# A change to a kernel

A Trainium2 kernel in Tile for eight cores. Each change is traced through the code before it is run; then its result is given, and at the end why.

## The inputs

From the reference program:

~~~python
kernel_name = 'mk_sandwich_d1_jaxref_r8_e312d3'
~~~

The reference program's inputs, by name, type and shape, before any split over the cores:

~~~text
L0_attn_x: bfloat16 [16, 256, 128]
L0_attn_W_qkv: bfloat16 [128, 384]
L0_attn_b_qkv: bfloat16 [384]
L0_attn_W_out: bfloat16 [128, 128]
L0_attn_b_out: bfloat16 [128]
L0_ffn_Wfc_s: bfloat16 [128, 512]
L0_ffn_bfc_s: bfloat16 [512]
L0_ffn_Wproj_s: bfloat16 [512, 128]
L0_ffn_bproj_s: bfloat16 [128]
L0_ffn_Wr: bfloat16 [128, 8]
L0_ffn_Wfc: bfloat16 [8, 128, 512]
L0_ffn_bfc: bfloat16 [8, 512]
L0_ffn_Wproj: bfloat16 [8, 512, 128]
L0_ffn_bproj: bfloat16 [8, 128]
~~~

## The kernel

This version passes the check below.

~~~python
import math
import concourse.bass as bass
import concourse.tile as tile
from concourse import mybir
from concourse.kernels.custom_comms.operand import get_peer_info
from concourse.libnrt import PhysicalAddress, logical_to_physical_core_id
F32 = mybir.dt.float32
F16 = mybir.dt.float16
BF16 = mybir.dt.bfloat16
U32 = mybir.dt.uint32
ALU = mybir.AluOpType
ACT = mybir.ActivationFunctionType
P = 128
D = 128
NB = 2
NT = 4
H = 16
NE = 8
C = 4
HID = C * P
SCALE = 8 ** -0.5
CH = 64
def input_shard_spec():
    return {"L0_attn_x": (("core_a", "core_b", "hbm"), None, None)}
def kernel(tc, ins, outs):
    nc = tc.nc
    out = outs[0]
    x = ins["L0_attn_x"]
    with (
        tc.sbuf_pool(name="const", bufs=1) as cp,
        tc.sbuf_pool(name="wts", bufs=1) as wp,
        tc.sbuf_pool(name="act", bufs=1) as ap,
        tc.sbuf_pool(name="work", bufs=3) as wk,
        tc.psum_pool(name="ph", bufs=2) as ph,
        tc.psum_pool(name="pa", bufs=2) as pa,
        tc.psum_pool(name="py", bufs=2) as py,
    ):
        nc.scalar.preload_act_table_set("natural_log_exp_and_others")
        x_sb = ap.tile([P, NB, 2, D], BF16, name="x_sb")
        xr = x[:, :, :].rearrange("b (p j) d -> b p j d", j=2)
        wqkv = wp.tile([P, 3 * D], BF16, name="wqkv")
        brow = wp.tile([P, 3 * D], BF16, name="brow")
        borow = wp.tile([P, D], BF16, name="borow")
        nc.sync.dma_start(out=x_sb[:, 0, :, :], in_=xr[0])
        nc.scalar.dma_start(out=wqkv[:], in_=ins["L0_attn_W_qkv"][:, :])
        nc.sync.dma_start(out=x_sb[:, 1, :, :], in_=xr[1])
        def zero(t, eng=None):
            (eng or nc.vector).memset(t.bitcast(F32), 0.0)
        onesr = cp.tile([P, P], F16, name="onesr")
        zero(onesr[:])
        nc.vector.memset(onesr[0:1, :], 1.0)
        onesf = cp.tile([1, P], F32, name="onesf")
        nc.gpsimd.memset(onesf[:], 1.0)
        epsd = cp.tile([1, H * 2], F32, name="epsd")
        nc.gpsimd.memset(epsd[:], 1e-6)
        ident = cp.tile([P, P], F16, name="ident")
        zero(ident[:])
        zero(brow[:])
        hblk = cp.tile([P, H], F32, name="hblk")
        nc.vector.memset(hblk[:], 1.0)
        mask01 = cp.tile([P, CH], F16, name="mask01")
        nc.vector.memset(mask01[:], 1.0)
        negm = cp.tile([P, 8, CH], BF16, name="negm")
        zero(negm[:])
        zero(borow[:])
        zrow = cp.tile([1, HID], BF16, name="zrow")
        zero(zrow[:])
        nc.scalar.dma_start(out=brow[0:1, :], in_=ins["L0_attn_b_qkv"][None, :])
        wout = wp.tile([P, D], BF16, name="wout")
        nc.sync.dma_start(out=wout[:], in_=ins["L0_attn_W_out"][:, :])
        nc.sync.dma_start(out=borow[0:1, :], in_=ins["L0_attn_b_out"][None, :])
        wrr = wp.tile([P, 2, NE], BF16, name="wrr")
        nc.sync.dma_start(out=wrr[:, 0, :], in_=ins["L0_ffn_Wr"][:, :])
        nc.sync.dma_start(out=wrr[:, 1, :], in_=ins["L0_ffn_Wr"][P - 1:P, :].broadcast_to([P, NE]))
        wraw = wp.tile([P, 9, HID], BF16, name="wraw")
        wlast = wp.tile([P, 9, HID], BF16, name="wlast")
        wfc = [wp.tile([P, HID], F16, name=f"wfc{e}") for e in range(9)]
        wpj = wp.tile([P, 9, C, D], BF16, name="wpj")
        bpj = wp.tile([P, D], BF16, name="bpj")
        zero(bpj[:])
        L = P - 1
        nc.sync.dma_start(out=wlast[L:P, :, :], in_=zrow[:].unsqueeze(1).broadcast_to([1, 9, HID]))
        nc.sync.dma_start(out=wraw[L:P, 1:9, :], in_=ins["L0_ffn_bfc"][None, :, :])
        nc.sync.dma_start(out=wraw[L:P, 0, :], in_=ins["L0_ffn_bfc_s"][None, :])
        for lo, hi in ((0, 2), (2, 5), (5, 8)):
            n = hi - lo
            nc.sync.dma_start(out=wraw[0:L, lo + 1:hi + 1, :], in_=ins["L0_ffn_Wfc"][lo:hi, 0:L, :].rearrange("e k h -> k e h"))
            nc.sync.dma_start(out=wlast[0:L, lo + 1:hi + 1, :],
                              in_=ins["L0_ffn_Wfc"][lo:hi, L:P, :].rearrange("e k h -> k e h").broadcast_to([L, n, HID]))
            nc.sync.dma_start(out=wpj[:, lo + 1:hi + 1, :, :],
                              in_=ins["L0_ffn_Wproj"][lo:hi, :, :].rearrange("e (p c) d -> p e c d", c=C))
        nc.sync.dma_start(out=wraw[0:L, 0, :], in_=ins["L0_ffn_Wfc_s"][0:L, :])
        nc.sync.dma_start(out=wlast[0:L, 0, :], in_=ins["L0_ffn_Wfc_s"][L:P, :].broadcast_to([L, HID]))
        nc.sync.dma_start(out=wpj[:, 0, :, :], in_=ins["L0_ffn_Wproj_s"][:, :].rearrange("(p c) d -> p c d", c=C))
        nc.sync.dma_start(out=bpj[1:9, :], in_=ins["L0_ffn_bproj"][:, :])
        nc.sync.dma_start(out=bpj[0:1, :], in_=ins["L0_ffn_bproj_s"][None, :])
        nc.gpsimd.affine_select(out=ident[:], in_=ident[:], compare_op=ALU.not_equal, fill=1.0, base=0,
                                pattern=[[-1, P]], channel_multiplier=1)
        epsc = cp.tile([P, 1], F32, name="epsc")
        nc.vector.memset(epsc[:], 1e-5)
        lnc = cp.tile([P, 1], F32, name="lnc")
        nc.vector.memset(lnc[:], math.log(2.0 / D))
        for c in range(2):
            sl = slice(c * CH, (c + 1) * CH)
            nc.gpsimd.affine_select(out=negm[sl, :, :], in_=negm[sl, :, :], compare_op=ALU.is_ge, fill=-1.0e30, base=0,
                                    pattern=[[0, 8], [1, CH]], channel_multiplier=-1)
        nc.gpsimd.affine_select(out=hblk[:], in_=hblk[:], compare_op=ALU.is_ge, fill=0.0, base=0,
                                pattern=[[-8, H]], channel_multiplier=1)
        nc.gpsimd.affine_select(out=hblk[:], in_=hblk[:], compare_op=ALU.is_ge, fill=0.0, base=7,
                                pattern=[[8, H]], channel_multiplier=-1)
        for c in range(2):
            sl = slice(c * CH, (c + 1) * CH)
            nc.gpsimd.affine_select(out=mask01[sl, :], in_=mask01[sl, :], compare_op=ALU.is_ge, fill=0.0, base=0,
                                    pattern=[[1, CH]], channel_multiplier=-1)
        hsel = cp.tile([P, 4], F32, name="hsel")
        identb = cp.tile([P, P], BF16, name="identb")
        vflat = [ap.tile([P, 2 * H * 2 * 9], F16, name=f"vblk{b}") for b in range(NB)]
        vblk = [v[:].rearrange("p (i h c e) -> p i h c e", i=2, h=H, c=2) for v in vflat]
        for b in range(NB):
            zero(vflat[b][:])
            for c in range(2):
                nc.gpsimd.memset(vblk[b][c * CH:(c + 1) * CH, :, :, c, 8:9], 1.0)
        iota8 = cp.tile([P, NE], F32, name="iota8")
        nc.gpsimd.iota(iota8[:], pattern=[[1, NE]], base=0, channel_multiplier=0,
                       allow_small_or_imprecise_dtypes=True)
        pm = cp.tile([P, 2, 2], F32, name="pm")
        nc.gpsimd.memset(pm[:, 0, :], 0.5)
        nc.gpsimd.memset(pm[:, 1, :], -0.5)
        neghalf = cp.tile([P, NT], F32, name="neghalf")
        nc.gpsimd.memset(neghalf[:], -0.5)
        gate = [ap.tile([P, 2, 9], F32, name=f"gate{b}") for b in range(NB)]
        gh = [ap.tile([P, 2, P], F16, name=f"gh{b}") for b in range(NB)]
        for b in range(NB):
            nc.gpsimd.memset(gate[b][:], 1.0)
            zero(gh[b][:], nc.gpsimd)
        def rsqrt_pool(dst, var):
            ve = wk.tile([P, 2], F32, name="ve")
            n = var.shape[1]
            nc.vector.tensor_scalar(out=ve[:, 0:n], in0=var, scalar1=1e-5, scalar2=None, op0=ALU.add)
            nc.gpsimd.tensor_tensor(out=dst, in0=ve[:, 0:n], in1=neghalf[:, 0:n], op=ALU.pow)
        def rsqrt_act(dst, var):
            n = var.shape[1]
            lnv = wk.tile([P, 2], F32, name="lnv")
            nc.scalar.activation(lnv[:, 0:n], var, ACT.Ln, bias=epsc[:])
            nc.scalar.activation(dst, lnv[:, 0:n], ACT.Exp, scale=-0.5)
        wqs = cp.tile([P, D], F16, name="wqs")
        bqs = cp.tile([P, D], F16, name="bqs")
        def scale_wq():
            nc.vector.tensor_scalar(out=wqs[:], in0=wqkv[:, 0:D], scalar1=SCALE, scalar2=None, op0=ALU.mult)
        def scale_bq():
            nc.vector.tensor_scalar(out=bqs[:], in0=brow[:, 0:D], scalar1=SCALE, scalar2=None, op0=ALU.mult)
        x1 = [[ap.tile([P, D], F32, name=f"x1_{b}{i}") for i in range(2)] for b in range(NB)]
        xf = [[ap.tile([P, D], F16, name=f"xf{b}{i}") for i in range(2)] for b in range(NB)]
        for b in range(NB):
            for i in range(2):
                nc.vector.memset(xf[b][i][:, D - 1:D], 1.0)
        xfT = [ap.tile([P, 2 * P], F16, name=f"xfT{b}") for b in range(NB)]
        acc = [[ap.tile([P, D], F32, name=f"acc{b}{i}") for i in range(2)] for b in range(NB)]
        out0 = ap.tile([P, 2, D], BF16, name="out0")
        out1 = ap.tile([P, 2, D], BF16, name="out1")
        wr = wp.tile([P, NE], F16, name="wr")
        S = [dict() for _ in range(NB)]
        def gather(cc, sem, dst, src):
            for arm in tc.SwitchCoreId([mybir.EngineType.Pool]):
                rank = arm.logical % 8
                first = arm.logical - rank
                at = [PhysicalAddress.from_phys(logical_to_physical_core_id(first + r, arm.node_id_4), node_id=arm.node_id_4)
                      for r in range(8)]
                if rank == 0:
                    cc.wait_entry_barrier(synchronizes=[dst[:]])
                    arrivals = sum(bin(get_peer_info(at[r], at[0]).peer_dma_mask).count("1") for r in range(1, 8))
                    cc.wait_inc(sem, arrivals, acquire=[dst[:]])
                else:
                    to = get_peer_info(at[rank], at[0])
                    cc.remote_dma(dst[:, rank, :], src, remote_sem=sem, pid=to.peer_pid, routing_id=to.peer_routing_id,
                                  dma_engine_mask=to.peer_dma_mask)
        hgs = {}
        ones2 = onesr[:].unsqueeze(1).broadcast_to([P, 2, P])
        def warm(n, pool, tag):
            w = pool.tile([P, 4, P], F32, name=tag)
            for _ in range(n):
                nc.tensor.matmul(w[:], lhsT=onesr[:], rhs=onesr[:].unsqueeze(1).broadcast_to([P, 4, P]), start=True, stop=True)
        def warm_s(b, n):
            for _ in range(n):
                nc.tensor.matmul(S[b]["ko"][:, 288:512], lhsT=onesr[:], rhs=ones2[:, :, 0:112], start=False, stop=True, skip_group_check=True)
        def warm_o(b, n):
            for _ in range(n):
                nc.tensor.matmul(S[b]["ko"][:, 0:256], lhsT=onesr[:], rhs=ones2, start=True, stop=True, skip_group_check=True)
        def ln1_bn(b, i):
            if i == 0:
                S[b]["mv"] = wk.tile([P, 2, 2], F32, name="mv")
                S[b]["rs"] = wk.tile([P, 2], F32, name="rs")
                S[b]["st1"] = [wk.tile([P, 6], F32, name="st", bufs=8) for _ in range(2)]
            nc.vector.bn_stats(out=S[b]["st1"][i][:], in_=x_sb[:, b, i, :])
        def ln1_fin(b):
            for i in range(2):
                nc.vector.bn_aggr(out=S[b]["mv"][:, i, :], in_=S[b]["st1"][i][:])
            rsqrt_act(S[b]["rs"][:], S[b]["mv"][:, :, 1])
        def ln1_apply(b):
            mv, rs = S[b]["mv"], S[b]["rs"]
            xn = wk.tile([P, 2, D], F16, name="xn", bufs=2)
            if b == 0:
                S[1]["tp2"] = S[0]["tp2"] = pa.tile([P, NB, 2, P], F16, name="a")
            tp = S[b]["tp2"][:, b, :, :]
            for i in range(2):
                nc.vector.tensor_scalar(out=xn[:, i, :], in0=x_sb[:, b, i, :], scalar1=mv[:, i, 0:1], scalar2=rs[:, i:i + 1],
                                        op0=ALU.subtract, op1=ALU.mult)
                nc.tensor.transpose(tp[:, i, :], xn[:, i, :], ident[:])
            S[b]["tp"] = tp
        def xnt(b, copy):
            xnT = wk.tile([P, 256], F16, name="xnT", bufs=2)
            copy(xnT[:].rearrange("k (p j) -> k j p", j=2), S[b]["tp"])
            S[b]["xnT"] = xnT
        def q_bias(b, q_ps, k_ps, one_bank):
            nc.tensor.matmul(k_ps, lhsT=brow[:, D:2 * D], rhs=ones2, start=True, stop=False, skip_group_check=True)
            nc.tensor.matmul(q_ps, lhsT=bqs[:], rhs=ones2, start=not one_bank, stop=False, skip_group_check=True)
            S[b]["qk"] = [q_ps, k_ps]
        def v_bias(b, v_ps):
            nc.tensor.matmul(v_ps[:], lhsT=onesr[:], rhs=brow[:, 2 * D:3 * D].unsqueeze(1).broadcast_to([P, 2, D]),
                             start=True, stop=False, skip_group_check=True)
            S[b]["v"] = v_ps
        def qk(b):
            xnT, qk_ps = S[b]["xnT"], S[b]["qk"]
            nc.tensor.matmul(qk_ps[0], lhsT=wqs[:], rhs=xnT[:], start=False, stop=True, skip_group_check=True)
            nc.tensor.matmul(qk_ps[1], lhsT=wqkv[:, D:2 * D], rhs=xnT[:], start=False, stop=True, skip_group_check=True)
        def expj(b, j):
            ee = wk.tile([P, 256], F16, name="eej", bufs=2)
            nc.scalar.activation(ee[:], S[b]["qk"][j], ACT.Exp)
            S[b].setdefault("ee", {})[j] = ee[:]
        def expf(b, both):
            ee = wk.tile([P, 2, 256], F16, name="ee", bufs=1)
            nc.scalar.activation(ee[:], both, ACT.Exp)
            S[b]["ee"] = [ee[:, j, :] for j in range(2)]
            S[b]["eef"] = ee[:]
        def vmm(b):
            xnT, v_ps = S[b]["xnT"], S[b]["v"]
            for i in range(2):
                nc.tensor.matmul(v_ps[:, i, :], lhsT=xnT[:, i * P:(i + 1) * P], rhs=wqkv[:, 2 * D:3 * D],
                                 start=False, stop=True, skip_group_check=True)
        def vev(b, c, copy):
            sl = slice(c * CH, (c + 1) * CH)
            copy(vblk[b][sl, :, :, c, 0:8], S[b]["v"][sl, :, :].rearrange("p i (h e) -> p i h e", h=H))
        def ee_min(ee):
            nc.vector.tensor_scalar(out=ee, in0=ee, scalar1=1.0, scalar2=1e-4, op0=ALU.min, op1=ALU.add)
        def feat(b, j):
            nm = "qk"[j] + "T"
            dst = ap.tile([P, 256], F16, name=f"{nm}{b}")
            S[b][nm] = dst
            nc.vector.scalar_tensor_tensor(out=dst[:], in0=S[b]["qk"][j], scalar=1.0001, in1=S[b]["ee"][j],
                                           op0=ALU.add, op1=ALU.max)
        def qx_new(b):
            S[b]["qx"] = ap.tile([P, 4, 256], F16, name=f"qx{b}")
        def qxa(b, j):
            nc.scalar.activation(S[b]["qx"][:, j, :], S[b]["qT"][:], ACT.Copy, scale=hsel[:, j:j + 1])
        def qxv(b, j):
            nc.vector.tensor_scalar(out=S[b]["qx"][:, j, :], in0=S[b]["qT"][:], scalar1=hsel[:, j:j + 1], scalar2=None, op0=ALU.mult)
        def kt(b, pool, tag):
            ko = pool.tile([P, 512], F32, name=tag)
            S[b]["ko"] = ko
            S[b]["o"] = ko[:, 0:288].rearrange("p (h c e) -> p h c e", h=H, c=2)
            ktp = ko[:, 384:512].bitcast(F16).rearrange("p (i n) -> p i n", i=2)
            for i in range(2):
                nc.tensor.transpose(ktp[:, i, :], S[b]["kT"][:, i * P:(i + 1) * P], ident[:])
            S[b]["ktp"] = ktp
        def ktev(b):
            ktok = ap.tile([P, 2, P], F16, name=f"ktok{b}")
            nc.vector.tensor_copy(ktok[:], S[b]["ktp"])
            S[b]["ktok"] = ktok
        def sc_new(b):
            s0 = ph.tile([P, 2, 2, 4, CH], F32, name="h")
            s1 = ph.tile([P, 2, 2, 4, CH], F32, name="h")
            S[b]["s"] = [s0[:, 0, :, :, :], s0[:, 1, :, :, :], s1[:, 0, :, :, :], s1[:, 1, :, :, :]]
            pt = lambda n, i: wk.tile([P, i, 4, CH], F16, name=f"PT{n}", bufs=2)
            w = [pt(r, 2) for r in (0, 2, 3)]
            S[b]["PT"] = {0: w[0], 2: w[1], 3: w[2]}
            S[b]["PT1"] = [pt(f"1{i}", 1) for i in range(2)]
        def sc_mask(b, rs=(2, 3, 1)):
            for r in rs:
                nc.tensor.matmul(S[b]["s"][r], lhsT=identb[:], rhs=negm[:], start=True, stop=False, skip_group_check=True)
        def sc(b):
            kT, qx, sps = S[b]["kT"], S[b]["qx"], S[b]["s"]
            for i in range(2):
                for c in range(2):
                    for r in range(4):
                        t0 = i * P + c * CH
                        nc.tensor.matmul(sps[r][c * CH:(c + 1) * CH, i, :, :],
                                         lhsT=kT[32 * r:32 * r + 32, t0:t0 + CH],
                                         rhs=qx[32 * r:32 * r + 32, :, t0:t0 + CH],
                                         start=(r == 0 and i == 0), stop=(i == 1), skip_group_check=True)
        def relu_r(b, r):
            nc.scalar.activation(S[b]["PT"][r][:], S[b]["s"][r], ACT.Relu)
        def relu_i(b, i, eng):
            dst, src = S[b]["PT1"][i][:, 0, :, :], S[b]["s"][1][:, i, :, :]
            if eng is nc.scalar:
                nc.scalar.activation(dst, src, ACT.Relu)
            else:
                nc.vector.tensor_scalar(out=dst, in0=src, scalar1=0.0, scalar2=None, op0=ALU.max)
        def maskv(b):
            nc.vector.tensor_tensor(out=S[b]["PT"][0][:], in0=S[b]["s"][0],
                                    in1=mask01[:].unsqueeze(1).unsqueeze(1).broadcast_to([P, 2, 4, CH]), op=ALU.mult)
        def states(b):
            ktok = S[b]["ktok"]
            st_ps = py.tile([P, 3, H, 9], F32, name="y")
            plan = [[(0, 0)], [(0, 0), (0, 1)], [(0, 0), (0, 1), (1, 0)]]
            for g, parts in enumerate(plan):
                for n, (i, c) in enumerate(parts):
                    nc.tensor.matmul(st_ps[:, g, :, :], lhsT=ktok[:, i, :], rhs=vblk[b][:, i, :, c, :],
                                     start=(n == 0), stop=(n == len(parts) - 1), skip_group_check=True)
            S[b]["st"] = st_ps
        def stm(b):
            t = wk.tile([P, 3, H, 9], F16, name="stm")
            nc.vector.tensor_tensor(out=t[:], in0=S[b]["st"][:],
                                    in1=hblk[:].unsqueeze(1).unsqueeze(3).broadcast_to([P, 3, H, 9]), op=ALU.mult)
            S[b]["stm"] = t
        def ao(b, groups, first=False):
            o_ps = S[b]["o"]
            seen = [not first] * 2
            for r, tiles in groups:
                for i in tiles:
                    for h in range(4):
                        pt = S[b]["PT1"][i][:, 0, h, :] if r == 1 else S[b]["PT"][r][:, i, h, :]
                        nc.tensor.matmul(o_ps[i * CH:(i + 1) * CH, 4 * r + h, :, :], lhsT=pt, rhs=vblk[b][:, i, 4 * r + h, :, :],
                                         start=not seen[i], stop=False, skip_group_check=True)
                        seen[i] = True
        def ao_eps(b):
            nc.tensor.matmul(S[b]["o"][:, :, :, 8], lhsT=onesf[:], rhs=epsd[:].rearrange("p (h c) -> p h c", c=2), start=False,
                             stop=False, skip_group_check=True)
        def ao_states(b):
            qT, st, o_ps = S[b]["qT"], S[b]["stm"], S[b]["o"]
            for i in range(2):
                for c in range(2):
                    g = 2 * i + c
                    if g == 0:
                        continue
                    nc.tensor.matmul(o_ps[i * CH:(i + 1) * CH, :, c, :], lhsT=qT[:, g * CH:(g + 1) * CH], rhs=st[:, g - 1, :, :],
                                     start=False, stop=(c == 1), skip_group_check=True)
        def nrm1(b):
            S[b]["rec"] = wk.tile([P, H, 2], F32, name="rec")
            nc.vector.reciprocal(out=S[b]["rec"][:], in_=S[b]["o"][:, :, :, 8])
        def nrm2(b):
            o_sb = wk.tile([P, 2, H, 8], F16, name="o_sb")
            nc.vector.tensor_tensor(out=o_sb[:].rearrange("p c h e -> p h c e"), in0=S[b]["o"][:, :, :, 0:8],
                                    in1=S[b]["rec"][:].unsqueeze(3).broadcast_to([P, H, 2, 8]), op=ALU.mult)
            S[b]["osb"] = o_sb
        def tpo(b):
            o_sb = S[b]["osb"]
            tp = S[b]["ktp"]
            for c in range(2):
                nc.tensor.transpose(tp[:, c, :], o_sb[:, c, :, :].rearrange("p h e -> p (h e)"), ident[:])
            S[b]["tpo"] = tp
        def yp_bias(b):
            y_ps = pa.tile([P, 2, D], F32, name="a")
            nc.tensor.matmul(y_ps[:], lhsT=onesr[:], rhs=borow[:].unsqueeze(1).broadcast_to([P, 2, D]), start=True, stop=False,
                             skip_group_check=True)
            S[b]["yp"] = y_ps
        def ot(b, copy):
            oT = wk.tile([P, 2, 2, CH], F16, name="oT")
            copy(oT[:].rearrange("p i c q -> p c i q"), S[b]["tpo"].rearrange("p c (i q) -> p c i q", i=2))
            S[b]["oT"] = oT
        def wo(b):
            oT, y_ps = S[b]["oT"], S[b]["yp"]
            oTj = oT[:].rearrange("p i c q -> p (i c q)").rearrange("p (n j) -> p j n", j=2)
            for i in range(2):
                nc.tensor.matmul(y_ps[:, i, :], lhsT=oTj[:, i, :], rhs=wout[:], start=False, stop=True, skip_group_check=True)
        def pair(b, m, r):
            mv = wk.tile([P, 2, 2], F32, name="mvp", bufs=4)
            rs = wk.tile([P, 2], F32, name="rsp", bufs=4)
            S[b][m] = [mv[:, i, :] for i in range(2)]
            S[b][m + "t"] = mv
            S[b][r] = [rs[:, i:i + 1] for i in range(2)]
            S[b][r + "t"] = rs
            return mv, rs
        lnp = {}
        def ln_bn(b, m, i, src):
            if i == 0:
                lnp[b, m] = [wk.tile([P, 6], F32, name="st", bufs=8) for _ in range(2)]
            nc.vector.bn_stats(out=lnp[b, m][i][:], in_=src)
        def ln_fin(b, m, r, rsqrt):
            mv, rs = pair(b, m, r)
            for i in range(2):
                nc.vector.bn_aggr(out=mv[:, i, :], in_=lnp[b, m][i][:])
            rsqrt(rs[:], mv[:, :, 1])
        def ln_joint(b, src, m, r, rsqrt=rsqrt_pool):
            for i in range(2):
                ln_bn(b, m, i, src(i))
            ln_fin(b, m, r, rsqrt)
        def vx_eps(b):
            S[b]["vxe"] = ap.tile([P, 2], F32, name=f"vxe{b}")
            nc.vector.tensor_scalar(out=S[b]["vxe"][:], in0=S[b]["mv"][:, :, 1], scalar1=1e-5, scalar2=None, op0=ALU.add)
        def cov(b, i):
            if i == 0:
                S[b]["cov"] = wk.tile([P, 2], F32, name="cov")
            junk = wk.tile([P, D], F32, name="prod", bufs=2)
            nc.vector.scalar_tensor_tensor(out=junk[:], in0=x_sb[:, b, i, :], scalar=S[b]["mv"][:, i, 0:1],
                                           in1=S[b]["yp"][:, i, :], op0=ALU.subtract, op1=ALU.mult,
                                           accum_out=S[b]["cov"][:, i:i + 1])
        def rsqrt_act2(dst, var):
            lnv = wk.tile([P, 2], F32, name="lnv")
            nc.scalar.activation(lnv[:], var, ACT.Ln, bias=epsc[:])
            nc.scalar.activation(dst, lnv[:], ACT.Exp, scale=-0.5)
            S[0]["rs2"] = wk.tile([P, 2], F32, name="rs2", bufs=1)
            nc.scalar.activation(S[0]["rs2"][:], lnv[:], ACT.Exp, scale=-0.5, bias=lnc[:])
        def vy_half(b):
            S[b]["vy"] = wk.tile([P, 2], F32, name="vy")
            nc.vector.tensor_scalar(out=S[b]["vy"][:], in0=S[b]["mvbt"][:, :, 1], scalar1=D / 2.0, scalar2=None, op0=ALU.mult)
        def tt(eng, name, in0, in1, op):
            t = wk.tile([P, 2], F32, name=name)
            eng.tensor_tensor(out=t[:], in0=in0, in1=in1, op=op)
            return t[:]
        def x1_w2(b):
            S[b]["w"] = wk.tile([P, 2], F32, name="xw")
            for i in range(2):
                nc.vector.scalar_tensor_tensor(out=S[b]["w"][:, i:i + 1], in0=S[b]["vy"][:, i:i + 1], scalar=S[b]["rb"][i],
                                               in1=S[b]["cov"][:, i:i + 1], op0=ALU.mult, op1=ALU.add)
        def cov2(b):
            S[b]["c2"] = wk.tile([P, 2], F32, name="c2")
            nc.vector.tensor_scalar(out=S[b]["c2"][:], in0=S[b]["cov"][:], scalar1=2.0 / D, scalar2=None, op0=ALU.mult)
        def x1_rs_act(b):
            S[b]["rc"], lnv = [], [wk.tile([P, 1], F32, name="lnv1") for _ in range(2)]
            for i in range(2):
                nc.scalar.activation(lnv[i][:], S[b]["w"][:, i:i + 1], ACT.Ln, bias=S[b]["vxe"][:, i:i + 1],
                                     scale=S[b]["rs2"][:, i:i + 1])
            for i in range(2):
                rc = wk.tile([P, 1], F32, name="rc1", bufs=4)
                nc.scalar.activation(rc[:], lnv[i][:], ACT.Exp, scale=-0.5)
                S[b]["rc"].append(rc[:])
        def x1_rs_pool(b):
            g, rs = nc.gpsimd, S[b]["rbt"][:]
            w = tt(g, "pw", tt(g, "pt", S[b]["mvbt"][:, :, 1], rs, ALU.mult), S[b]["c2"][:], ALU.add)
            ve = tt(g, "pv", tt(g, "pu", w, rs, ALU.mult), S[b]["vxe"][:], ALU.add)
            rc = wk.tile([P, 2], F32, name="rc2", bufs=1)
            g.tensor_tensor(out=rc[:], in0=ve, in1=neghalf[:, 0:2], op=ALU.pow)
            S[b]["rc"] = [rc[:, i:i + 1] for i in range(2)]
        def x1_mean(b):
            cm = wk.tile([P, 2], F32, name="cm", bufs=2)
            nc.vector.tensor_tensor(out=cm[:], in0=S[b]["mvbt"][:, :, 0], in1=S[b]["rbt"][:], op=ALU.mult)
            mc = tt(nc.vector, "mc", cm[:], S[b]["mv"][:, :, 0], ALU.add)
            S[b]["cm"], S[b]["mc"] = cm, [mc[:, i:i + 1] for i in range(2)]
        def x1_add(b, i):
            nc.vector.scalar_tensor_tensor(out=x1[b][i][:], in0=S[b]["yp"][:, i, :], scalar=S[b]["rb"][i],
                                           in1=x_sb[:, b, i, :], op0=ALU.mult, op1=ALU.add)
        def xf_apply(b, i):
            nc.vector.tensor_scalar(out=xf[b][i][:, 0:D - 1], in0=x1[b][i][:, 0:D - 1], scalar1=S[b]["mc"][i],
                                    scalar2=S[b]["rc"][i], op0=ALU.subtract, op1=ALU.mult)
        def xf_tr(b, i):
            if i == 0:
                S[b]["tpx"] = pa.tile([P, 2 * P], F16, name="a")
            nc.tensor.transpose(S[b]["tpx"][:, i * P:(i + 1) * P], xf[b][i][:], ident[:])
        def xf_ev(b, copy):
            copy(xfT[b][:], S[b]["tpx"][:])
        def x1_fix(b):
            for i in range(2):
                nc.gpsimd.tensor_scalar(out=x1[b][i][:], in0=x1[b][i][:], scalar1=S[b]["cm"][:, i:i + 1], scalar2=0.0,
                                        op0=ALU.subtract, op1=ALU.add)
        def logits(b):
            lg = pa.tile([P, 2, NE], F32, name="a")
            for i in range(2):
                nc.tensor.matmul(lg[:, i, :], lhsT=xfT[b][:, i * P:(i + 1) * P], rhs=wr[:], start=True, stop=True)
            S[b]["lg"] = lg
        def route_max(b):
            S[b]["mx"] = wk.tile([P, 2, NE], F32, name="mx")
            for i in range(2):
                nc.vector.max(out=S[b]["mx"][:, i, :], in_=S[b]["lg"][:, i, :])
        def route_ix(b):
            S[b]["ix"] = wk.tile([P, 2, NE], U32, name="ix")
            for i in range(2):
                nc.vector.max_index(out=S[b]["ix"][:, i, :], in_max=S[b]["mx"][:, i, :], in_values=S[b]["lg"][:, i, :])
        def route_dd(b):
            S[b]["dd"] = wk.tile([P, 2], F32, name="dd")
            mx = S[b]["mx"]
            nc.vector.tensor_tensor(out=S[b]["dd"][:], in0=mx[:, :, 0], in1=mx[:, :, 1], op=ALU.subtract)
        def route_ixf(b):
            S[b]["ixf"] = wk.tile([P, 2, 2], F32, name="ixf")
            nc.vector.tensor_copy(S[b]["ixf"][:], S[b]["ix"][:, :, 0:2])
        def route1(b):
            route_max(b)
            route_ix(b)
            route_dd(b)
            route_ixf(b)
        def tanh(b):
            th = wk.tile([P, 2], F32, name="th")
            nc.scalar.activation(th[:], S[b]["dd"][:], ACT.Tanh, scale=0.5)
            S[b]["th"] = th
        def route2(b):
            ixf, th = S[b]["ixf"], S[b]["th"]
            oh = wk.tile([P, 2, 2, NE], F32, name="oh")
            nc.vector.tensor_tensor(out=oh[:], in0=iota8[:].unsqueeze(1).unsqueeze(1).broadcast_to([P, 2, 2, NE]),
                                    in1=ixf[:].rearrange("p i k -> p k i").unsqueeze(3).broadcast_to([P, 2, 2, NE]),
                                    op=ALU.is_equal)
            ab = wk.tile([P, 2, 2], F32, name="ab")
            nc.gpsimd.tensor_tensor(out=ab[:], in0=S[b]["th"][:].unsqueeze(1).broadcast_to([P, 2, 2]), in1=pm[:], op=ALU.mult)
            nc.gpsimd.tensor_scalar(out=ab[:], in0=ab[:], scalar1=0.5, scalar2=None, op0=ALU.add)
            nc.gpsimd.tensor_tensor(out=oh[:], in0=oh[:], in1=ab[:].unsqueeze(3).broadcast_to([P, 2, 2, NE]), op=ALU.mult)
            nc.gpsimd.tensor_tensor(out=gate[b][:, :, 1:9], in0=oh[:, 0, :, :], in1=oh[:, 1, :, :], op=ALU.add)
        gTs = {}
        def gate_h(b):
            nc.gpsimd.tensor_copy(gh[b][:, :, 0:9], gate[b][:])
        def gate_tr(b):
            S[b]["gtp"] = pa.tile([P, 2, P], F16, name="a")
            for i in range(2):
                nc.tensor.transpose(S[b]["gtp"][:, i, :], gh[b][:, i, :], ident[:])
        def gate_ev(b, copy):
            gTs[b] = wk.tile([P, 2, P], F16, name="gT", bufs=2)
            copy(gTs[b][:], S[b]["gtp"][:])
        def fc(u):
            e, b = u
            h_ps = ph.tile([P, C, 256], F32, name="h")
            for c in range(C):
                wsl = wfc[e][:].rearrange("p (q c) -> p c q", c=C)[:, c, :]
                nc.tensor.matmul(h_ps[:, c, :], lhsT=wsl, rhs=xfT[b][:], start=True, stop=True)
            hgs[u] = h_ps
        def act(u):
            hg = wk.tile([P, C, 256], F16, name="hg", bufs=5)
            nc.scalar.activation(hg[:], hgs[u][:], ACT.Gelu_apprx_tanh)
            hgs[u] = hg
        yps = {}
        def proj(u, tiles=(0, 1), pool=None):
            e, b = u
            hg = hgs[u]
            y_ps = pa.tile([P, 2, D], F32, name="a") if pool is pa else py.tile([P, 2, D], F32, name="y")
            for i in tiles:
                if e == 0:
                    nc.tensor.matmul(y_ps[:, i, :], lhsT=gTs[b][:, i, :], rhs=bpj[:], start=(i == tiles[0]), stop=False,
                                     skip_group_check=True)
                for c in range(C):
                    nc.tensor.matmul(y_ps[:, i, :], lhsT=hg[:, c, i * P:(i + 1) * P], rhs=wpj[:, e, c, :],
                                     start=(e != 0 and c == 0 and i == tiles[0]), stop=(c == C - 1), skip_group_check=True)
                yps[u, i] = y_ps
        def accum(u, i):
            e, b = u
            y_ps = yps[u, i]
            if e == 1:
                nc.vector.tensor_scalar(out=acc[b][i][:], in0=y_ps[:, i, :], scalar1=gate[b][:, i, e:e + 1], scalar2=None,
                                        op0=ALU.mult)
            else:
                nc.vector.scalar_tensor_tensor(out=acc[b][i][:], in0=y_ps[:, i, :], scalar=gate[b][:, i, e:e + 1],
                                               in1=acc[b][i][:], op0=ALU.mult, op1=ALU.add)
        def f_center(b, i):
            nc.vector.tensor_scalar(out=acc[b][i][:], in0=acc[b][i][:], scalar1=S[b]["mvd"][i][:, 0:1], scalar2=None,
                                    op0=ALU.subtract)
        def f_out(b, i, dst):
            nc.vector.scalar_tensor_tensor(out=dst, in0=acc[b][i][:], scalar=S[b]["rd"][i], in1=x1[b][i][:], op0=ALU.mult,
                                           op1=ALU.add)
        fst = {}
        def f_bn(b, i):
            fst[i] = wk.tile([P, 6], F32, name="st", bufs=8)
            nc.vector.bn_stats(out=fst[i][:], in_=acc[b][i][:])
        def f_fin(b):
            mv = [wk.tile([P, 2], F32, name="mvc", bufs=4) for _ in range(2)]
            rd = [wk.tile([P, 1], F32, name="rc", bufs=4) for _ in range(2)]
            lnv = [wk.tile([P, 1], F32, name="lnv1") for _ in range(2)]
            S[b]["mvd"], S[b]["rd"] = [m[:] for m in mv], [r[:] for r in rd]
            for i in range(2):
                nc.vector.bn_aggr(out=mv[i][:], in_=fst[i][:])
            for i in range(2):
                nc.scalar.activation(lnv[i][:], mv[i][:, 1:2], ACT.Ln, bias=epsc[:])
            for i in range(2):
                nc.scalar.activation(rd[i][:], lnv[i][:], ACT.Exp, scale=-0.5)
        def back_tables():
            nc.scalar.preload_act_table_set("natural_log_exp_and_others")
        def switch_tables(rc):
            junk = wk.tile([P, 1], F32, name="junk")
            nc.scalar.activation(junk[:], rc, ACT.Gelu_apprx_tanh)
        every0 = ap.tile([P, 8, 2 * D], BF16, name="every0")
        every1 = ap.tile([P, 8, 2 * D], BF16, name="every1")
        outr = out[:, :, :].rearrange("(r b) (p j) d -> b p r (j d)", b=NB, j=2)
        nc.gpsimd.memset(every1[:].rearrange("p r f -> p (r f)").bitcast(F32), 0.0)
        units = [(e, b) for b in range(NB) for e in (1, 2, 3, 4, 5, 6, 7, 8, 0)]
        def wprep(e):
            nc.gpsimd.tensor_tensor(out=wfc[e][:], in0=wraw[:, e, :], in1=wlast[:, e, :], op=ALU.subtract)
        ET = mybir.EngineType
        with tc.manual_schedule(engines={ET.PE, ET.DVE, ET.Activation, ET.Pool}):
            V, A = nc.vector.tensor_copy, nc.scalar.copy
            for e in range(1, 6):
                wprep(e)
            warm(6, ph, "h")
            ln1_bn(0, 0)
            ln1_bn(0, 1)
            ln1_fin(0)
            scale_wq()
            ln1_bn(1, 0)
            scale_bq()
            nc.vector.tensor_copy(identb[:], ident[:])
            sc_new(0)
            q_bias(0, *[S[0]["s"][r][:, 0, :, :].rearrange("p j q -> p (j q)") for r in (2, 0)], False)
            ln1_apply(0)
            v0 = py.tile([P, 2, D], F32, name="y")
            v1 = pa.tile([P, 2, D], F32, name="a")
            v_bias(0, v0[:])
            v_bias(1, v1[:])
            ln1_bn(1, 1)
            ln1_fin(1)
            xnt(0, V)
            nc.vector.tensor_reduce(out=hsel[:], in_=hblk[:].rearrange("p (r j) -> p j r", r=4),
                                    axis=mybir.AxisListType.X, op=ALU.add)
            qk(0)
            sc_mask(0, (1,))
            expj(0, 0)
            expj(0, 1)
            ln1_apply(1)
            vmm(0)
            xnt(1, A)
            qk1 = py.tile([P, 2, 256], F32, name="y")
            q_bias(1, qk1[:, 0, :], qk1[:, 1, :], True)
            ee_min(S[0]["ee"][0])
            feat(0, 0)
            qx_new(0)
            ee_min(S[0]["ee"][1])
            qxa(0, 0)
            qxa(0, 1)
            qxv(0, 2)
            feat(0, 1)
            qxv(0, 3)
            qk(1)
            sc_mask(0, (2, 3))
            expf(1, qk1[:])
            vev(0, 0, V)
            vev(0, 1, A)
            kt(0, pa, "a")
            sc(0)
            ktev(0)
            relu_r(0, 2)
            relu_r(0, 3)
            maskv(0)
            relu_i(0, 0, nc.vector)
            relu_i(0, 1, nc.scalar)
            states(0)
            stm(0)
            vmm(1)
            ee_min(S[1]["eef"])
            feat(1, 0)
            ao(0, ((2, (0, 1)),), True)
            ao_eps(0)
            ao(0, ((0, (0, 1)), (3, (0, 1)), (1, (0, 1))))
            ao_states(0)
            vev(1, 0, A)
            vev(1, 1, A)
            nrm1(0)
            nrm2(0)
            feat(1, 1)
            qx_new(1)
            for j in range(3):
                qxa(1, j)
            qxv(1, 3)
            sc_new(1)
            sc_mask(1)
            yp_bias(0)
            tpo(0)
            ot(0, V)
            kt(1, py, "y")
            sc(1)
            wo(0)
            ktev(1)
            vx_eps(0)
            vx_eps(1)
            relu_r(1, 2)
            relu_r(1, 3)
            for i in range(2):
                ln_bn(0, "mvb", i, S[0]["yp"][:, i, :])
            ln_fin(0, "mvb", "rb", rsqrt_act2)
            cov(0, 0)
            vy_half(0)
            cov(0, 1)
            x1_w2(0)
            x1_rs_act(0)
            x1_add(0, 0)
            x1_add(0, 1)
            x1_mean(0)
            relu_i(1, 0, nc.scalar)
            relu_i(1, 1, nc.scalar)
            switch_tables(S[0]["rc"][1])
            states(1)
            warm_o(1, 7)
            xf_apply(0, 0)
            xf_tr(0, 0)
            xf_apply(0, 1)
            warm_o(1, 1)
            xf_tr(0, 1)
            xf_ev(0, V)
            warm_o(1, 2)
            for e in (6, 7, 8):
                wprep(e)
            nc.vector.tensor_tensor(out=wr[:], in0=wrr[:, 0, :], in1=wrr[:, 1, :], op=ALU.subtract)
            maskv(1)
            stm(1)
            fc(units[0])
            act(units[0])
            logits(0)
            fc(units[1])
            ao(1, ((2, (0, 1)), (3, (0, 1)), (1, (0, 1))), True)
            ao_eps(1)
            ao(1, ((0, (0, 1)),))
            ao_states(1)
            route_max(0)
            route_ix(0)
            route_dd(0)
            route_ixf(0)
            tanh(0)
            act(units[1])
            route2(0)
            nrm1(1)
            nrm2(1)
            wprep(0)
            U = units
            mid = {
                1: lambda: wo(1),
                3: lambda: gate_tr(0),
                4: lambda: gate_ev(0, A),
                5: lambda: (xf_tr(1, 0), xf_tr(1, 1), xf_ev(1, A)),
                6: lambda: logits(1),
                9: lambda: tanh(1),
                12: lambda: gate_tr(1),
                13: lambda: gate_ev(1, A),
            }
            def accs(n, between=()):
                accum(U[n], 0)
                for f in between:
                    f()
                accum(U[n], 1)
            yp1 = lambda i: S[1]["yp"][:, i, :]
            dve = {
                0: lambda: (yp_bias(1), tpo(1), gate_h(0), accs(0, [lambda: ot(1, V)])),
                1: lambda: (ln_bn(1, "mvb", 0, yp1(0)), ln_bn(1, "mvb", 1, yp1(1)),
                            ln_fin(1, "mvb", "rb", rsqrt_pool), cov(1, 0), cov(1, 1), cov2(1), x1_rs_pool(1),
                            accs(1), x1_add(1, 0), x1_add(1, 1), x1_mean(1)),
                2: lambda: (accs(2), xf_apply(1, 0), xf_apply(1, 1), x1_fix(0), x1_fix(1)),
                7: lambda: (accs(7), route1(1)),
                9: lambda: (route2(1), accs(9), gate_h(1)),
                10: lambda: (accs(10, [lambda: (ln_bn(0, "mvd", 0, acc[0][0][:]), ln_bn(0, "mvd", 1, acc[0][1][:]))]),
                             ln_fin(0, "mvd", "rd", rsqrt_pool)),
                11: lambda: accs(11, [lambda: (f_center(0, 0), f_center(0, 1))]),
                12: lambda: accs(12, [lambda: (f_out(0, 0, out0[:, 0, :]), f_out(0, 1, out0[:, 1, :]))]),
            }
            def slot(n):
                if n + 2 < 18:
                    fc(U[n + 2])
                if n in mid:
                    mid[n]()
                if n + 2 < 18:
                    act(U[n + 2])
                if n == 15:
                    back_tables()
                proj(U[n])
                dve[n]() if n in dve else accs(n)
            for n in range(13):
                slot(n)
            with tc.collective(replica_groups=[list(range(8))], shared_outs=[every0[:], every1[:]], sems=2) as cc:
                cc.remote_dma_broadcast_einops(every0[:], out0[:].rearrange("p t d -> p (t d)"), remote_sem=cc.sems[0],
                                               repeat="R p f -> S p R f")
                cc.wait_inc(cc.sems[0], 16, acquire=[every0[:]])
                nc.sync.dma_start(out=outr[0], in_=every0[:])
                for n in range(13, 16):
                    slot(n)
                proj(U[16])
                proj(U[17], (0,), pa)
                proj(U[17], (1,))
                accs(16)
                accum(U[17], 0)
                accum(U[17], 1)
                f_bn(1, 0)
                f_bn(1, 1)
                f_fin(1)
                f_center(1, 0)
                f_center(1, 1)
                f_out(1, 0, out1[:, 0, :])
                f_out(1, 1, out1[:, 1, :])
                gather(cc, cc.sems[1], every1, out1[:].rearrange("p t d -> p (t d)"))
                nc.sync.dma_start(out=outr[1][:, 1:8, :], in_=every1[:, 1:8, :])
                nc.scalar.dma_start(out=outr[1][:, 0, :], in_=out1[:].rearrange("p t d -> p (t d)"))
~~~

## The check

Each version is built for the chip and then run in the instruction-level simulator with its race detector on. The run must end, and the outputs must be finite and agree with the reference within bounds. A version can fail by a data race, a semaphore race, a deadlock, NaN or inf, wrong values, a read of memory that it has not written, or a refusal by the build. The simulator fills memory that was never written with NaN and refuses most reads of bytes that still belong to an earlier tile. Tile gives a tile its slot at its first write; tiles of one tag take their slots in the order in which the code first writes them, while other ready work may be reordered; a deadlock over slots is found when the kernel is built.

## Change 1, to the kernel above

~~~diff
--- before.py
+++ after.py
@@ -20,6 +20,7 @@
 HID = C * P
 SCALE = 8 ** -0.5
 CH = 64
+EPS_HI = 137 * 2.0 ** -27
 def input_shard_spec():
     return {"L0_attn_x": (("core_a", "core_b", "hbm"), None, None)}
 def kernel(tc, ins, outs):
@@ -49,10 +50,11 @@
         onesr = cp.tile([P, P], F16, name="onesr")
         zero(onesr[:])
         nc.vector.memset(onesr[0:1, :], 1.0)
-        onesf = cp.tile([1, P], F32, name="onesf")
-        nc.gpsimd.memset(onesf[:], 1.0)
-        epsd = cp.tile([1, H * 2], F32, name="epsd")
-        nc.gpsimd.memset(epsd[:], 1e-6)
+        nc.vector.memset(onesr[64:65, :], 1.0)
+        epsd = cp.tile([P, H * 2], BF16, name="epsd")
+        zero(epsd[:], nc.gpsimd)
+        nc.gpsimd.memset(epsd[0:1, :], EPS_HI)
+        nc.gpsimd.memset(epsd[64:65, :], 1e-6 - EPS_HI)
         ident = cp.tile([P, P], F16, name="ident")
         zero(ident[:])
         zero(brow[:])
@@ -301,29 +303,27 @@
         def states(b):
             ktok = S[b]["ktok"]
             st_ps = py.tile([P, 3, H, 9], F32, name="y")
-            plan = [[(0, 0)], [(0, 0), (0, 1)], [(0, 0), (0, 1), (1, 0)]]
-            for g, parts in enumerate(plan):
-                for n, (i, c) in enumerate(parts):
-                    nc.tensor.matmul(st_ps[:, g, :, :], lhsT=ktok[:, i, :], rhs=vblk[b][:, i, :, c, :],
-                                     start=(n == 0), stop=(n == len(parts) - 1), skip_group_check=True)
+            plan = [(0, 0, 0), (1, 0, 0), (2, 0, 0), (2, 1, 0), (1, 0, 1), (2, 0, 1)]
+            for n, (g, i, c) in enumerate(plan):
+                sl = slice(c * CH, (c + 1) * CH)
+                nc.tensor.matmul(st_ps[:, g, :, :], lhsT=ktok[sl, i, :], rhs=vblk[b][sl, i, :, c, :],
+                                 start=(n == 0), stop=(n == len(plan) - 1), skip_group_check=True)
             S[b]["st"] = st_ps
         def stm(b):
             t = wk.tile([P, 3, H, 9], F16, name="stm")
             nc.vector.tensor_tensor(out=t[:], in0=S[b]["st"][:],
                                     in1=hblk[:].unsqueeze(1).unsqueeze(3).broadcast_to([P, 3, H, 9]), op=ALU.mult)
             S[b]["stm"] = t
-        def ao(b, groups, first=False):
+        def ao(b, groups):
             o_ps = S[b]["o"]
-            seen = [not first] * 2
             for r, tiles in groups:
-                for i in tiles:
-                    for h in range(4):
+                for h in range(4):
+                    for i in tiles:
                         pt = S[b]["PT1"][i][:, 0, h, :] if r == 1 else S[b]["PT"][r][:, i, h, :]
                         nc.tensor.matmul(o_ps[i * CH:(i + 1) * CH, 4 * r + h, :, :], lhsT=pt, rhs=vblk[b][:, i, 4 * r + h, :, :],
-                                         start=not seen[i], stop=False, skip_group_check=True)
-                        seen[i] = True
+                                         start=False, stop=False, skip_group_check=True)
         def ao_eps(b):
-            nc.tensor.matmul(S[b]["o"][:, :, :, 8], lhsT=onesf[:], rhs=epsd[:].rearrange("p (h c) -> p h c", c=2), start=False,
+            nc.tensor.matmul(S[b]["o"][:, :, :, 8], lhsT=onesr[:], rhs=epsd[:].rearrange("p (h c) -> p h c", c=2), start=True,
                              stop=False, skip_group_check=True)
         def ao_states(b):
             qT, st, o_ps = S[b]["qT"], S[b]["stm"], S[b]["o"]
@@ -431,11 +431,12 @@
             rc = wk.tile([P, 2], F32, name="rc2", bufs=1)
             g.tensor_tensor(out=rc[:], in0=ve, in1=neghalf[:, 0:2], op=ALU.pow)
             S[b]["rc"] = [rc[:, i:i + 1] for i in range(2)]
-        def x1_mean(b):
-            cm = wk.tile([P, 2], F32, name="cm", bufs=2)
-            nc.vector.tensor_tensor(out=cm[:], in0=S[b]["mvbt"][:, :, 0], in1=S[b]["rbt"][:], op=ALU.mult)
-            mc = tt(nc.vector, "mc", cm[:], S[b]["mv"][:, :, 0], ALU.add)
-            S[b]["cm"], S[b]["mc"] = cm, [mc[:, i:i + 1] for i in range(2)]
+        def x1_cm(b):
+            S[b]["cm"] = wk.tile([P, 2], F32, name="cm", bufs=2)
+            nc.vector.tensor_tensor(out=S[b]["cm"][:], in0=S[b]["mvbt"][:, :, 0], in1=S[b]["rbt"][:], op=ALU.mult)
+        def x1_mc(b):
+            mc = tt(nc.vector, "mc", S[b]["cm"][:], S[b]["mv"][:, :, 0], ALU.add)
+            S[b]["mc"] = [mc[:, i:i + 1] for i in range(2)]
         def x1_add(b, i):
             nc.vector.scalar_tensor_tensor(out=x1[b][i][:], in0=S[b]["yp"][:, i, :], scalar=S[b]["rb"][i],
                                            in1=x_sb[:, b, i, :], op0=ALU.mult, op1=ALU.add)
@@ -617,6 +618,7 @@
             vev(0, 0, V)
             vev(0, 1, A)
             kt(0, pa, "a")
+            ao_eps(0)
             sc(0)
             ktev(0)
             relu_r(0, 2)
@@ -629,9 +631,7 @@
             vmm(1)
             ee_min(S[1]["eef"])
             feat(1, 0)
-            ao(0, ((2, (0, 1)),), True)
-            ao_eps(0)
-            ao(0, ((0, (0, 1)), (3, (0, 1)), (1, (0, 1))))
+            ao(0, ((2, (0, 1)), (0, (0, 1)), (3, (0, 1)), (1, (0,)), (1, (1,))))
             ao_states(0)
             vev(1, 0, A)
             vev(1, 1, A)
@@ -641,15 +641,15 @@
             qx_new(1)
             for j in range(3):
                 qxa(1, j)
-            qxv(1, 3)
             sc_new(1)
             sc_mask(1)
             yp_bias(0)
             tpo(0)
             ot(0, V)
+            qxv(1, 3)
             kt(1, py, "y")
+            wo(0)
             sc(1)
-            wo(0)
             ktev(1)
             vx_eps(0)
             vx_eps(1)
@@ -663,9 +663,10 @@
             cov(0, 1)
             x1_w2(0)
             x1_rs_act(0)
+            x1_cm(0)
             x1_add(0, 0)
+            x1_mc(0)
             x1_add(0, 1)
-            x1_mean(0)
             relu_i(1, 0, nc.scalar)
             relu_i(1, 1, nc.scalar)
             switch_tables(S[0]["rc"][1])
@@ -687,9 +688,8 @@
             act(units[0])
             logits(0)
             fc(units[1])
-            ao(1, ((2, (0, 1)), (3, (0, 1)), (1, (0, 1))), True)
             ao_eps(1)
-            ao(1, ((0, (0, 1)),))
+            ao(1, ((2, (0, 1)), (3, (0, 1)), (1, (0, 1)), (0, (0, 1))))
             ao_states(1)
             route_max(0)
             route_ix(0)
@@ -722,7 +722,7 @@
                 0: lambda: (yp_bias(1), tpo(1), gate_h(0), accs(0, [lambda: ot(1, V)])),
                 1: lambda: (ln_bn(1, "mvb", 0, yp1(0)), ln_bn(1, "mvb", 1, yp1(1)),
                             ln_fin(1, "mvb", "rb", rsqrt_pool), cov(1, 0), cov(1, 1), cov2(1), x1_rs_pool(1),
-                            accs(1), x1_add(1, 0), x1_add(1, 1), x1_mean(1)),
+                            x1_cm(1), accs(1), x1_add(1, 0), x1_mc(1), x1_add(1, 1)),
                 2: lambda: (accs(2), xf_apply(1, 0), xf_apply(1, 1), x1_fix(0), x1_fix(1)),
                 7: lambda: (accs(7), route1(1)),
                 9: lambda: (route2(1), accs(9), gate_h(1)),
~~~

### Trace

1. The hunks, in order.
 - `EPS_HI` is a new constant.
 - `onesr` gains row 64. `onesf` goes. `epsd` becomes a `[P, 32]` BF16 tile with rows 0 and 64 set.
 - `states` goes from 128-row operands to 64-row slices `sl`, with one `start` for the whole `st_ps` bank (tag "y").
 - `ao` loses its `first` flag and loops h outside i. `ao_eps` takes `start=True` and `onesr`.
 - `x1_mean` splits into `x1_cm` and `x1_mc`.
 - `ao_eps(0)` moves to just after `kt(0)`. The `ao(0)` group order changes.
 - `qxv(1, 3)` moves after `ot(0, V)`. `wo(0)` moves before `sc(1)`.
 - `x1_cm(0)`/`x1_mc(0)` are placed around the `x1_add` calls.
 - `ao_eps(1)` moves in front of a single `ao(1)` call.
 - `dve[1]` uses the split mean.

2. Epsilon operands. `zero(epsd[:], nc.gpsimd)` writes all 128 rows as 16 fp32 words each, then rows 0 and 64 are overwritten on the same engine and in the same cores' partitions. Tile orders the overlapping writes, and every row is written before use. 137 needs eight significant bits, so `EPS_HI` = 1.0207e-6 is exact in BF16, and the second row is about -2.07e-8. The sum is 1e-6 up to a BF16 rounding of the small term. The operand pair F16 × BF16 already occurs in `v_bias`. K grows from 1 to 128, and both operands have 128 partitions. This is legal, and the value is right.

3. Does row 64 of `onesr` corrupt the other users? `v_bias` multiplies by `brow`, whose row 64 holds zero from `zero(brow[:])`; the DMA writes only `brow[0:1, :]`. `q_bias` uses `brow` and `bqs`, which is a scaled copy of it. `yp_bias` uses `borow`, likewise zeroed and loaded only in row 0. Each product with row 64 is zero. `warm` and `warm_o` only produce discarded sums. Closed by the two `zero` calls.

4. Written-bits of the `o` bank for b=0. `kt` fills columns 384:512 by transposes. `ao_eps(0)` with `start=True` then clears bits over the bank in all four quadrants, leaves the transposed data in place, and writes column 8 of every (h, c). `ktev(0)` still reads the transposed data. Then `ao` with `start=False`: at r=2, h=0, i=0 it writes partitions 0-63 and 18 columns. The 16 value columns have clear bits and are overwritten, while the two column-8 entries accumulate on epsilon. At i=1 partitions 64-127 are other quadrants, so their bits are independent. In the middle (r=3, h=0) and at the end (r=1, h=3, i=1) the same holds with fresh columns. Four r by four h cover all 16 heads, so 288 columns are written on all partitions before `ao_states` adds. Every element has a defined value.

5. For b=1, `warm_o(1, ...)` writes columns 0:256 with `start=True`. All three calls come before `ao_eps(1)`, which clears the bits again. `ao(1)` covers groups 2, 3, 1, 0, so the junk is overwritten everywhere. Closed by `ao_eps(1)` standing directly before `ao(1, ...)`.

6. `states`, arithmetic. The plan is (g,i,c): (0,0,0), (1,0,0), (2,0,0), (2,1,0), (1,0,1), (2,0,1). `vblk` at chunk index c is non-zero only on the rows `sl` of that c, because `vev` and the ones memset write only those rows after `zero`. Dropping the other 64 rows therefore changes nothing. Entry 0 clears the bank. Entries 1 and 2 find clear bits and overwrite. Entries 3, 4 and 5 accumulate: g=2 gets (0,0), (1,0), (0,1) and g=1 gets (0,0), (0,1), as before. The sums would be right if the writes land one after another.

7. `states`, placement in the array. Do all six matmuls still use the same rows of the array? `lhsT=ktok[sl, i, :]` starts at partition 0 for c=0 and at 64 for c=1. The row tile follows from where the operands start, so entries 0-3 use rows 0-63 and entries 4-5 use rows 64-127. Each output is `st_ps[:, g, :, :]`, M=128 and N=144 fp32. The tile is 3·144·4 = 1728 bytes, so all of it lies in one bank, on all four quadrants.

8. Is entry 3 (2,1,0) ordered against entry 4 (1,0,1)? They follow one another on the same engine, with no other instruction between them. The Trainium skill's tensor engine page says matmuls of different row tiles run concurrently, starting about 4 ns apart, and complete in program order. Entry 3 streams 144 columns, tens of nanoseconds even warm, so entry 4 is writing the bank while entry 3 still is. Entry 5 also shares the bank but uses the row tile of entry 4.

9. What that overlap means: the Trainium skill's PSUM page states that different row tiles may not access one bank at the same time, that software must synchronise them, and that the chip raised a collision for such writes at four or more fp32 columns. Here there are 144. Tile gives two instructions on this engine queue order only, which does not suffice across row tiles, and the code adds no wait. Could the operand wait of entry 4 separate them? `ktok` and `vblk[b]` are already needed in full or in part by entry 0, and the chunk-1 copy `vev(0, 1, A)` is issued well before, so nothing forces entry 4 to wait for entry 3 to finish. The hazard stands.

10. Contrast with `sc`: its row tiles r=0..3 go to `S[b]["s"][r]`. Each is 2·4·64·4 = 2048 bytes, one bank of its own, so no two row tiles meet there. The column tiles c in one bank are allowed. In `ao` the operands span all 128 rows, so i only selects column tiles on different quadrants. That closes `ao` and `sc`, but not `states`.

11. Moved work on the queues. `qxv(1, 3)` needs `qT` from `feat(1, 0)`, written earlier, and it precedes `sc(1)`. `ot(0, V)` waits for `tpo(0)`, which is earlier on the tensor queue and needs `nrm2(0)`, earlier on the vector queue. `wo(0)` needs `oT` and `yp`, both produced before it. `kt(1)` takes the slot of the `st_ps` of `states(0)`, last read by `stm(0)`, already issued on the vector queue. No cycle appears.

12. The mean split. `x1_cm` writes `S[b]["cm"]` before `x1_mc` reads it, in both placements. `xf_apply` reads `mc` later, and `x1_fix` reads `cm` in `dve[2]` or after. The tags "cm" and "mc" are first written in the same b order as before. This closes.

13. Weighing: epsilon, written-bits, queue order and the mean split hold. The remaining fault is entry 3 against entry 4 in `states`: two row tiles writing one PSUM bank with nothing ordering them, already met at `states(0)`. Before `states(0)` no fault was found. The forecast is a race report over the PSUM bank. The remaining doubt is whether the detector treats tensor-queue order as sufficient, in which case the values are right and the version passes.

Verdict before the run: it fails with a data race (chance of passing: 29 in 100).

### Result

The version failed with a data race.

~~~text
concourse.bass_interp.WorkerRaceCondition: Worker process crashed during simulation: 1 (exit code 1), 2 (exit code 1), 3 (exit code 1), 4 (exit code 1), 5 (exit code 1), 6 (exit code 1), 7 (exit code 1), 8 (exit code 1)
Worker 1 raised bass_rust.PsumBankConflict: PSUM bank conflict (core 0): PE WRITE(y_375) and the earlier PE WRITE(y_375) both use PSUM bank 6, partitions 0-31, and nothing orders them: the earlier instruction is PE instruction #96 and engine PE is only synchronized with PE instructions through #56. PSUM collision: two Tensor Engine matmuls from different row tiles (stationary operands at SBUF partitions 0 and 64, tiling mode 64x128) write the same PSUM bank quadrant (partitions 0-127 and 0-127) without ordering. The PE array runs different row tiles of one tiling mode concurrently; on trn2 thi [cut]
Prior Instruction I-379 :  PE Matmult out=[dt.float32@y_375_set+288:[[432, 128], [1, 144]]] in=[dt.float16@vblk0_200_set+288:[[576, 64], [18, 16], [1, 9]], dt.float16@ktok0_368_set+128:[[256, 64], [1, 128]]] start_tensor_calc=False stop_tensor_calc=False tile_size=(64, 128) tile_position=(0, 0) ldweights=False  layer=timed_kernel
Current Instruction I-380 :  PE Matmult wait:S[Pool_88]>=13 out=[dt.float32@y_375_set+144:[[432, 128], [1, 144]]] in=[dt.float16@vblk0_200_set+36873:[[576, 64], [18, 16], [1, 9]], dt.float16@ktok0_368_set+16384:[[256, 64], [1, 128]]] start_tensor_calc=False stop_tensor_calc=False tile_size=(64, 128) tile_position=(64, 0) ldweights=False  layer=timed_kernel
Prior Instruction Traceback:
File "kernel.py", line 629, in kernel
states(0)
File "kernel.py", line 309, in states
nc.tensor.matmul(st_ps[:, g, :, :], lhsT=ktok[sl, i, :], rhs=vblk[b][sl, i, :, c, :],
~~~

## Trying a fix

Steps 7 to 9 found this. I-379 is entry 3 at tile (0, 0), I-380 entry 4 at (64, 0), both into `y_375`, bank 6; the order reaches only #56, not #96. All eight banks are taken, so full rows for c=1 must remove the second row tile.

~~~diff
--- before.py
+++ after.py
@@ -304,7 +304,7 @@
             ktok = S[b]["ktok"]
             st_ps = py.tile([P, 3, H, 9], F32, name="y")
-            plan = [(0, 0, 0), (1, 0, 0), (2, 0, 0), (2, 1, 0), (1, 0, 1), (2, 0, 1)]
+            plan = [(1, 0, 1), (2, 0, 1), (0, 0, 0), (1, 0, 0), (2, 0, 0), (2, 1, 0)]
             for n, (g, i, c) in enumerate(plan):
-                sl = slice(c * CH, (c + 1) * CH)
+                sl = slice(0, P if c == 1 else CH)
                 nc.tensor.matmul(st_ps[:, g, :, :], lhsT=ktok[sl, i, :], rhs=vblk[b][sl, i, :, c, :],
                                  start=(n == 0), stop=(n == len(plan) - 1), skip_group_check=True)
~~~

Only row tile 0 of the 64-row mode remains. Full-row matmuls come first, then half-row ones, the sequence `sc_mask` and `sc` already use in one bank. Rows 0-63 of `vblk` at c=1 are zero, so the sums stay, and the first entry clears the bank. The risk is a mixed-mode rule in the cut message, or a later fault in batch 1 that this stop hid; both seem small. Chance of passing: 87 in 100.

The patched version passed the check.

The run confirms that the version passes with every `states` operand starting at partition 0; it was not run on a chip. The patch cures the fault and gives up the 64-row operands for the two c=1 matmuls. The new plan order was not tested alone. "full rows for c=1 must remove the second row tile" is too strong: a semaphore wait between the two row tiles would also order them. The precedent named in the try is not exact: the matmuls in `sc` have 32-row operands, so it shows full-row matmuls before 32-row ones, not before half-row ones. The code shows no second place where two row tiles meet in one bank and quadrant.

## Why change 1 failed

The rule that decides the case stands on the Trainium skill's PSUM page and in the message: matmuls of different row tiles of one tiling mode must not write one bank and quadrant at once, and software must order them. Different addresses inside the bank do not help. A chip would meet the same collision.

Before the change every matmul in `states` used all 128 rows, so there was no second row tile for its writes to meet.

The trace in hindsight. The forecast was right. Steps 7 to 9 decided it: row tile from the start partition, one shared bank, and queue order not enough.

Step 9 is loose about the wait: I-380 does carry one, `S[Pool_88]>=13`, but on Pool, so the conclusion that nothing orders it behind I-379 stands.

Step 2's "in the same cores' partitions" is false for row 64. A Pool compute instruction counts its cores from its operand's start partition, so the memset of `epsd[64:65, :]` runs on the first core, while in `zero` that row belonged to the fifth. Queue order alone would not order those two writes on a chip. Tile orders the overlapping writes, as step 2 says, so step 13 is right when it says that epsilon holds. The patched version keeps these lines, so they are not the fault reported here. The numbers of step 2 hold: 137·2^-27 is 1.02073e-6, and the second row is -2.073e-8.

Step 1's "The `ao(0)` group order changes" is also wrong: the groups still come as 2, 0, 3, 1. Only `ao_eps(0)` has left the sequence, group 1 is split by i, and the loops over h and i are swapped.

The doubt in step 13, whether the detector accepts queue order across row tiles, is settled: it does not. The patched version shows that the values are right with the c=1 operands at full height and the plan reordered.

To carry over. When a matmul's operands are sliced to fewer partitions, check each start partition: matmuls whose operands start at 0 and at 64 with a 64-row tile are different row tiles, and must not write one PSUM bank quadrant at the same time. Within one tiling mode, queue order does not keep them apart; a semaphore wait that covers the earlier matmul does.
